# A change to a kernel

A Trainium2 kernel in Tile for eight cores. Each change is traced through the code before it is run; then its result is given, and at the end why.

## The inputs

From the reference program:

~~~python
kernel_name = 'mk_seq_postln_d1_jaxref_r8_bbdcb9'
~~~

The reference program's inputs, by name, type and shape, before any split over the cores:

~~~text
L0_attn_x: bfloat16 [1, 1024, 256]
L0_attn_wq: bfloat16 [2048, 256]
L0_attn_wk: bfloat16 [512, 256]
L0_attn_wv: bfloat16 [512, 256]
L0_attn_wo: bfloat16 [256, 2048]
L0_attn_q_gamma: bfloat16 [128]
L0_attn_k_gamma: bfloat16 [128]
L0_ffn_sw1: bfloat16 [2, 256, 176]
L0_ffn_sb1: bfloat16 [2, 176]
L0_ffn_sw2: bfloat16 [2, 176, 256]
L0_ffn_sb2: bfloat16 [2, 256]
L0_ffn_rw1: bfloat16 [32, 256, 176]
L0_ffn_rb1: bfloat16 [32, 176]
L0_ffn_rw2: bfloat16 [32, 176, 256]
L0_ffn_rb2: bfloat16 [32, 256]
L0_ffn_router_w: bfloat16 [256, 32]
L0_ffn_router_b: bfloat16 [32]
~~~

## The kernel

This version passes the check below.

~~~python
from contextlib import ExitStack
import concourse.bass as bass
import concourse.tile as tile
from concourse import mybir
BF = mybir.dt.bfloat16
F16 = mybir.dt.float16
F32 = mybir.dt.float32
ACT = mybir.ActivationFunctionType
ALU = mybir.AluOpType
AX = mybir.AxisListType
ENG = mybir.EngineType
T = 1024
D = 256
HD = 128
NB = 8
NE = 32
HID = 176
RT = 44
NT = 47
CAP = 50.0
EPS_QK = 1e-6
EPS_LN = 1e-5
GROUPS = [list(range(8))]
LATE = 7
PIECES = 4
ORDER = [3, 7, 6, 5, 4, 2, 1, 0]
def input_shard_spec():
    r = ("core_a", "core_b", "hbm")
    kv = ("core_a", "core_b")
    return {
        "L0_attn_wq": (r, None),
        "L0_attn_wk": (kv, None),
        "L0_attn_wv": (kv, None),
        "L0_attn_wo": (None, r),
    }
def kernel(tc, ins, outs):
    nc = tc.nc
    x = ins["L0_attn_x"][0]
    wq, wk, wv, wo = (ins["L0_attn_" + n] for n in ("wq", "wk", "wv", "wo"))
    qg, kg = ins["L0_attn_q_gamma"], ins["L0_attn_k_gamma"]
    sw1, sb1, sw2, sb2 = (ins["L0_ffn_" + n] for n in ("sw1", "sb1", "sw2", "sb2"))
    rw1, rb1, rw2, rb2 = (ins["L0_ffn_" + n] for n in ("rw1", "rb1", "rw2", "rb2"))
    rtw, rtb = ins["L0_ffn_router_w"], ins["L0_ffn_router_b"]
    out = outs[0][0]
    mm = nc.tensor.matmul
    act = nc.scalar.activation
    V = nc.vector
    G = nc.gpsimd
    S = nc.sync
    with ExitStack() as top:
        cp = top.enter_context(tc.sbuf_pool(name="const", bufs=1))
        wp = top.enter_context(tc.sbuf_pool(name="work", bufs=2))
        sp = top.enter_context(tc.sbuf_pool(name="small", bufs=4))
        x_sb = cp.tile([128, NB, D], BF, name="x_sb")
        wqk_sb = cp.tile([128, 4, D], BF, name="wqk_sb")
        wo_sb = cp.tile([128, 2, D], BF, name="wo_sb")
        gam = cp.tile([128, 2], BF, name="gam")
        x_own = cp.tile([128, D], BF, name="x_own")
        xr = x.rearrange("(b p) d -> p b d", p=128)
        S.dma_start(out=x_sb[:, 0:2, :], in_=xr[:, 0:2, :])
        nc.scalar.dma_start(out=wqk_sb[:, 2, :], in_=wk[:, :])
        S.dma_start(out=x_sb[:, 2:4, :], in_=xr[:, 2:4, :])
        nc.scalar.dma_start(out=wqk_sb[:, 0:2, :], in_=wq.rearrange("(h p) d -> p h d", p=128))
        S.dma_start(out=x_sb[:, 4:6, :], in_=xr[:, 4:6, :])
        nc.scalar.dma_start(out=wqk_sb[:, 3, :], in_=wv[:, :])
        S.dma_start(out=x_sb[:, 6:8, :], in_=xr[:, 6:8, :])
        S.dma_start(out=gam[:, 0:1], in_=qg.rearrange("(p o) -> p o", o=1))
        S.dma_start(out=gam[:, 1:2], in_=kg.rearrange("(p o) -> p o", o=1))
        S.dma_start(out=wo_sb[:], in_=wo.rearrange("(c p) h -> p c h", p=128))
        pid = S.partition_id()
        S.dma_start(out=x_own[:], in_=x.rearrange("(p s) d -> s p d", s=8)[bass.ds(pid, 1), :, :].rearrange("o p d -> (o p) d"))
        rw_b = cp.tile([128, 2, NE], BF, name="rw_b")
        rb_b = cp.tile([1, NE], BF, name="rb_b")
        b1_b = cp.tile([128, 48], BF, name="b1_b")
        b2x = cp.tile([128, D], BF, name="b2x")
        b2s = cp.tile([2, D], BF, name="b2s")
        G.memset(b2x[:], 0.0)
        G.memset(b1_b[:], 0.0)
        w1 = cp.tile([128, 2, NE * HID], BF, name="w1")
        w1s = cp.tile([128, 2, 2 * HID], BF, name="w1s")
        w2 = cp.tile([128, NT, D], BF, name="w2")
        w1v = w1.rearrange("p k (e h) -> p k e h", h=HID)
        r1v = rw1.rearrange("e (k p) h -> p k e h", p=128)
        for k in range(2):
            S.dma_start(out=w1s[:, k, :].rearrange("p (e h) -> p e h", h=HID),
                        in_=sw1.rearrange("e (k p) h -> p k e h", p=128)[:, k, :, :])
        for k in range(2):
            S.dma_start(out=w1v[:, k, :, :], in_=r1v[:, k, :, :])
        s2v = sw2.rearrange("e r d -> (e r) d")
        S.dma_start(out=w2[:, 44:46, :], in_=s2v[0:256, :].rearrange("(t p) d -> p t d", p=128))
        S.dma_start(out=w2[0:96, 46, :], in_=s2v[256:352, :])
        S.dma_start(out=rw_b[:], in_=rtw.rearrange("(k p) e -> p k e", p=128))
        S.dma_start(out=rb_b[:], in_=rtb.rearrange("(o e) -> o e", o=1))
        r2v = rw2.rearrange("e r d -> (e r) d").rearrange("(p t) d -> p t d", t=RT)
        for t0 in range(0, RT, 22):
            S.dma_start(out=w2[:, t0:t0 + 22, :], in_=r2v[:, t0:t0 + 22, :])
        S.dma_start(out=b1_b[:, 0:RT], in_=rb1.rearrange("e h -> (e h)").rearrange("(p t) -> p t", t=RT))
        sbf = sb1.rearrange("e h -> (e h)")
        S.dma_start(out=b1_b[:, 44:46], in_=sbf[0:256].rearrange("(t p) -> p t", p=128))
        S.dma_start(out=b1_b[0:96, 46:47], in_=sbf[256:352].rearrange("(p o) -> p o", o=1))
        S.dma_start(out=b2x.rearrange("(e r) d -> e r d", r=4)[:, 0, :], in_=rb2[:, :])
        S.dma_start(out=b2s[:], in_=sb2[:, :])
        id_b = cp.tile([128, 128], BF, name="id_b")
        id_h = cp.tile([128, 128], F16, name="id_h")
        maskl = cp.tile([128, 128], BF, name="maskl")
        maskp = cp.tile([128, 128], F16, name="maskp")
        ones_b = cp.tile([128, 128], BF, name="ones_b")
        zsel = cp.tile([128, 240], BF, name="zsel")
        b1 = cp.tile([128, 48], F32, name="b1")
        gg = cp.tile([128, 1], F32, name="gg")
        epsq = cp.tile([128, 1], F32, name="epsq")
        epsk = cp.tile([128, 1], F32, name="epsk")
        epsl = cp.tile([128, 1], F32, name="epsl")
        half2 = cp.tile([2, 128], BF, name="half2")
        warm = cp.tile([128, 512], BF, name="warm")
        xT = cp.tile([128, 2, T], BF, name="xT")
        wT = cp.tile([128, 2, 4, 128], BF, name="wT")
        woT = cp.tile([128, 2, D], BF, name="woT")
        qT = cp.tile([128, 2, T], BF, name="qT")
        kT = cp.tile([128, T], BF, name="kT")
        v_sb = cp.tile([128, NB, 128], BF, name="v_sb")
        cq = cp.tile([128, 2, NB], F32, name="cq")
        recv = cp.tile([128, 8, D], BF, name="recv")
        def affine(o, pattern, cmp, fill, base, cm):
            G.affine_select(out=o, in_=o, pattern=pattern, compare_op=cmp, fill=fill, base=base, channel_multiplier=cm)
        with tc.collective(replica_groups=GROUPS, shared_outs=[recv[:]], sems=3) as cc, \
                tc.manual_schedule(engines={ENG.PE, ENG.Activation, ENG.DVE, ENG.Pool}), ExitStack() as work:
            V.memset(warm[:], 0.0)
            V.memset(id_b[:], 1.0)
            V.memset(epsq[:], EPS_QK * HD * CAP * CAP)
            V.memset(epsk[:], EPS_QK)
            V.memset(epsl[:], EPS_LN)
            V.memset(maskl[:], 0.0)
            V.memset(maskp[:], 0.0)
            V.memset(ones_b[:], 1.0)
            V.memset(id_h[:], 1.0)
            V.memset(half2[:], 0.5)
            affine(id_b[:], [[-1, 128]], ALU.is_equal, 0.0, 0, 1)
            affine(id_h[:], [[-1, 128]], ALU.is_equal, 0.0, 0, 1)
            affine(maskl[:], [[-1, 128]], ALU.is_ge, -1e30, 0, 1)
            affine(maskp[:], [[-1, 128]], ALU.is_ge, -1000.0, 0, 1)
            G.memset(zsel[:], 0.0)
            def acopy(o, i):
                act(o, i, ACT.Copy)
            nc.scalar.preload_act_table_set("natural_log_exp_and_others")
            pa = work.enter_context(tc.psum_pool(name="pa", bufs=1))
            pre = tc.psum_pool(name="pp", bufs=2)
            pp = pre.__enter__()
            def bank(name, shape, dt):
                return pa.tile(shape, dt, name=name, bufs=2 if name == "tp" else 1)
            def pbank(name, shape, dt):
                return pp.tile(shape, dt, name=name, bufs=2) if name in "ka" else bank(name, shape, dt)
            wps = pbank("k", [128, 512], F32)
            for _ in range(4):
                mm(wps[:], lhsT=warm[:, 0:128], rhs=warm[:], start=True, stop=True)
            sqk = cp.tile([128, T], BF, name="sqk")
            sqq = cp.tile([128, 2, T], BF, name="sqq")
            lnk = cp.tile([128, T], F32, name="lnk")
            rkb = cp.tile([128, T], F32, name="rkb")
            lnq = cp.tile([128, 2, NB], F32, name="lnq")
            def x_transpose(b0, name, copy):
                ps = pbank(name, [128, 2, 256], BF)
                for k in range(2):
                    for j in range(2):
                        nc.tensor.transpose(ps[:, k, 128 * j:128 * j + 128], x_sb[:, b0 + j, 128 * k:128 * k + 128], id_b[:])
                copy(xT[:, :, 128 * b0:128 * b0 + 256], ps[:])
            def w_transpose(j0, n, name, copy):
                ps = pbank(name, [128, 2, n, 128], BF)
                for k in range(2):
                    for j in range(n):
                        nc.tensor.transpose(ps[:, k, j, :], wqk_sb[:, j0 + j, 128 * k:128 * k + 128], id_b[:])
                copy(wT[:, :, j0:j0 + n, :], ps[:])
            def cs(c):
                return slice(512 * c, 512 * c + 512)
            def proj(c, j, name):
                ps = pbank(name, [128, 512], F32)
                for k in range(2):
                    mm(ps[:], lhsT=wT[:, k, j, :], rhs=xT[:, k, cs(c)], start=(k == 0), stop=(k == 1))
                return ps
            def k_sum(c, name):
                ps = pbank(name, [128, 512], F32)
                mm(ps[:], lhsT=ones_b[:], rhs=sqk[:, cs(c)], start=True, stop=True)
                return ps
            def k_ln(c):
                act(lnk[:, cs(c)], ss_ps[c][:], ACT.Ln, bias=epsk[:], scale=1.0 / HD)
            def k_exp(c):
                act(rkb[:, cs(c)], lnk[:, cs(c)], ACT.Exp, scale=-0.5)
            def k_scale(c):
                V.scalar_tensor_tensor(kT[:, cs(c)], k_ps[c][:], gg[:], rkb[:, cs(c)], op0=ALU.mult, op1=ALU.mult)
            def q_square(c, h, eng):
                eng.tensor_tensor(sqq[:, h, cs(c)], qT[:, h, cs(c)], qT[:, h, cs(c)], op=ALU.mult)
            def q_ss(c, h):
                for j in range(4 * c, 4 * c + 4):
                    mm(ss_q[:, h, j:j + 1], lhsT=sqq[:, h, 128 * j:128 * j + 128], rhs=ones_b[:, 0:1], start=True, stop=True)
            k_ps, ss_ps = {}, {}
            x_transpose(0, "a", V.tensor_copy)
            w_transpose(2, 1, "tp", V.tensor_copy)
            x_transpose(2, "a", acopy)
            w_transpose(0, 2, "tp", V.tensor_copy)
            x_transpose(4, "o", V.tensor_copy)
            x_transpose(6, "misc", V.tensor_copy)
            k_ps[0] = proj(0, 2, "k")
            act(sqk[:, cs(0)], k_ps[0][:], ACT.Square)
            w_transpose(3, 1, "tp", V.tensor_copy)
            V.tensor_tensor(gg[:], gam[:, 0:1], gam[:, 1:2], op=ALU.mult)
            q00 = proj(0, 0, "a")
            V.tensor_copy(qT[:, 0, cs(0)], q00[:])
            q_square(0, 0, G)
            k_ps[1] = proj(1, 2, "k")
            act(sqk[:, cs(1)], k_ps[1][:], ACT.Square)
            q01 = proj(0, 1, "a")
            V.tensor_copy(qT[:, 1, cs(0)], q01[:])
            q_square(0, 1, G)
            ss_ps[0] = k_sum(0, "tp")
            k_ln(0)
            q10 = proj(1, 0, "o")
            acopy(qT[:, 0, cs(1)], q10[:])
            q11 = proj(1, 1, "misc")
            V.tensor_copy(qT[:, 1, cs(1)], q11[:])
            ss_ps[1] = k_sum(1, "tp")
            k_exp(0)
            k_ln(1)
            q_square(1, 0, V)
            q_square(1, 1, V)
            k_exp(1)
            k_scale(0)
            v_ps = [pbank("tp", [128, 4, 128], F32), pbank("tp", [128, 4, 128], F32)]
            def v_proj(c):
                for j in range(4 * c, 4 * c + 4):
                    for k in range(2):
                        mm(v_ps[c][:, j % 4, :], lhsT=xT[:, k, 128 * j:128 * j + 128], rhs=wT[:, k, 3, :], start=(k == 0), stop=(k == 1))
            ss_q = pbank("o", [128, 2, NB], F32)
            v_proj(0)
            q_ss(0, 0)
            q_ss(0, 1)
            q_ss(1, 0)
            q_ss(1, 1)
            act(lnq[:], ss_q[:], ACT.Ln, bias=epsq[:], scale=CAP * CAP)
            act(cq[:], lnq[:], ACT.Exp, scale=-0.5)
            nc.scalar.preload_act_table(ACT.Tanh)
            k_scale(1)
            pre.__exit__(None, None, None)
            ps_pool = tc.psum_pool(name="ps_s", bufs=2)
            ps_s = ps_pool.__enter__()
            v_proj(1)
            for c in range(2):
                V.tensor_copy(v_sb[:, 4 * c:4 * c + 4, :], v_ps[c][:])
            ps = pbank("misc", [128, 2, 2, 128], BF)
            for h in range(2):
                for c in range(2):
                    nc.tensor.transpose(ps[:, h, c, :], wo_sb[:, c, 128 * h:128 * h + 128], id_b[:])
            V.tensor_copy(woT[:].rearrange("p h d -> p (h d)"), ps[:].rearrange("p h c d -> p (h c d)"))
            V.tensor_reduce(zsel[:, 112:128], id_b[:].rearrange("p (r a) -> p a r", a=16), axis=AX.X, op=ALU.max)
            total = {s_: 0 for s_ in cc.sems}
            st = {}
            def scores(i, h):
                n = 128 * (i + 1)
                if h == 0:
                    st[i] = dict(t=wp.tile([128, 2, T], F16, name="t_", bufs=4))
                s = ps_s.tile([128, T], F32, name="s", bufs=2)
                for c0 in range(0, n, 512):
                    c1 = min(n, c0 + 512)
                    mm(s[:, c0:c1], lhsT=qT[:, h, 128 * i:128 * i + 128], rhs=kT[:, c0:c1], start=True, stop=True)
                mm(s[:, n - 128:n], lhsT=id_b[:], rhs=maskl[:], start=False, stop=True, skip_group_check=True)
                act(st[i]["t"][:, h, 0:n], s[:, 0:n], ACT.Tanh, scale=cq[:, h, i:i + 1])
            def rowmax(i):
                n = 128 * (i + 1)
                t_ = st[i]["t"]
                m = st[i]["m"] = sp.tile([128, 2], F32, name="m")
                src, w, f = t_, n, 0
                while w >= 256 and f < 3:
                    dst = wp.tile([128, 2, w // 2], F16, name="fold%d" % f)
                    V.tensor_tensor(dst[:], src[:, :, 0:w // 2], src[:, :, w // 2:w], op=ALU.max)
                    src, w, f = dst, w // 2, f + 1
                V.tensor_reduce(m[:], src[:, :, 0:w], axis=AX.X, op=ALU.max, negate=True)
            def shift(i):
                n = 128 * (i + 1)
                t_, m = st[i]["t"], st[i]["m"]
                V.tensor_scalar(t_[:, 0, 0:n], t_[:, 0, 0:n], m[:, 0:1], None, op0=ALU.add)
                if i >= 2:
                    G.tensor_scalar(t_[:, 1, 0:n], t_[:, 1, 0:n], 1.0, m[:, 1:2], op0=ALU.mult, op1=ALU.add)
                else:
                    V.tensor_scalar(t_[:, 1, 0:n], t_[:, 1, 0:n], m[:, 1:2], None, op0=ALU.add)
            def probs(i, h):
                d = st[i]
                if h == 0:
                    d["p"] = wp.tile([128, 2, NB, 128], BF, name="pT", bufs=3)
                for j0 in range(0, i + 1, 4):
                    j1 = min(i + 1, j0 + 4)
                    tp = bank("tp", [128, 4, 128], F32)
                    for j in range(j0, j1):
                        mm(tp[:, j - j0, :], lhsT=d["t"][:, h, 128 * j:128 * j + 128], rhs=id_h[:], start=True, stop=(j < i))
                        if j == i:
                            mm(tp[:, j - j0, :], lhsT=maskp[:], rhs=id_h[:], start=False, stop=True)
                    act(d["p"][:, h, j0:j1, :], tp[:, 0:j1 - j0, :], ACT.Exp, scale=CAP)
            def pv(i, name="o"):
                d = st[i]
                d["o"] = bank(name, [128, 260], F32)
                for j in range(i + 1):
                    mm(d["o"][:, 0:256], lhsT=v_sb[:, j, :], rhs=d["p"][:, :, j, :], start=(j == 0), stop=(j == i))
                for h in range(2):
                    for j in range(i + 1):
                        mm(d["o"][:, 256 + h:257 + h], lhsT=d["p"][:, h, j, :], rhs=ones_b[:, 0:1], start=(j == 0), stop=(j == i))
            def out_t(i):
                d = st[i]
                d["oT"] = wp.tile([128, 2, 128], BF, name="oT")
                V.tensor_copy(d["oT"][:].rearrange("p h q -> p (h q)"), d["o"][:, 0:256])
                d["rs"] = sp.tile([128, 2], F32, name="rs")
                V.reciprocal(d["rs"][:], d["o"][:, 256:258])
            def late_t(i):
                d = st[i]
                d["oT"] = wp.tile([128, 2, 128], BF, name="oT")
                d["rs"] = sp.tile([128, 2], F32, name="rs")
                V.reciprocal(d["rs"][:], d["o"][:, 256:258])
                acopy(d["oT"][:].rearrange("p h q -> p (h q)"), d["o"][:, 0:256])
            def out_proj(i, pr):
                for h in range(2):
                    mm(pr[:, h, :], lhsT=st[i]["oT"][:, h, :], rhs=woT[:, h, :], start=True, stop=True)
                st[i]["pr"] = pr
            def out_scale(i):
                d = st[i]
                d["tmp"] = wp.tile([128, D], F32, name="tmp")
                V.tensor_scalar(d["tmp"][:], d["pr"][:, 0, :], d["rs"][:, 0:1], None, op0=ALU.mult)
            def late_scale(i):
                d = st[i]
                d["tmp"] = wp.tile([128, D], F32, name="tmp")
                act(d["tmp"][:], d["pr"][:, 0, :], ACT.Copy, scale=d["rs"][:, 0:1])
            def out_send(i, sem):
                d = st[i]
                part = wp.tile([128, D], BF, name="part", bufs=8)
                V.scalar_tensor_tensor(part[:], d["pr"][:, 1, :], d["rs"][:, 1:2], d["tmp"][:], op0=ALU.mult, op1=ALU.add)
                total[sem] += cc.remote_dma_broadcast_einops(recv[:, i, :], part[:], remote_sem=sem, rearrange="R (a S) c -> S (R a) c")
            def spin(ps, n):
                for _ in range(n):
                    mm(ps[:, 0:128], lhsT=warm[:, 0:128], rhs=warm[:, 0:128], start=True, stop=True)
            def gather(acc, blocks, sem):
                cc.wait_inc(sem, total[sem], acquire=[recv[:, i, :] for i in blocks])
                for i in blocks:
                    mm(acc[:], lhsT=zsel[:, 112 - 16 * i:240 - 16 * i], rhs=recv[:, i, :], start=False, stop=(i == ORDER[-1]))
            def nth(k):
                return ORDER[k] if 0 <= k < NB else None
            for k in range(LATE):
                pt, pm, pe, po = nth(k), nth(k - 1), nth(k - 2), nth(k - 3)
                if pe is not None:
                    probs(pe, 0)
                    if pe < 4:
                        probs(pe, 1)
                scores(pt, 0)
                if po is not None:
                    pv(po)
                if pe is not None and pe >= 4:
                    probs(pe, 1)
                scores(pt, 1)
                if pm is not None:
                    rowmax(pm)
                if po is not None:
                    out_t(po)
                if pm is not None:
                    shift(pm)
                if po is not None:
                    out_proj(po, bank("misc", [128, 2, D], F32))
                    out_scale(po)
                    out_send(po, cc.sems[0])
            b4, b2, b1_, b0 = ORDER[4:]
            sa, sb, sc = cc.sems
            probs(b2, 0)
            probs(b2, 1)
            scores(b0, 0)
            scores(b0, 1)
            ps_pool.__exit__(None, None, None)
            pd = work.enter_context(tc.psum_pool(name="pd", bufs=1))
            def prbank():
                return pd.tile([128, 2, D], F32, name="pr", bufs=2)
            pv(b4, "o")
            rowmax(b1_)
            shift(b1_)
            late_t(b4)
            probs(b1_, 0)
            probs(b1_, 1)
            out_proj(b4, prbank())
            rowmax(b0)
            shift(b0)
            pv(b2, "misc")
            late_scale(b4)
            out_send(b4, sa)
            late_t(b2)
            probs(b0, 0)
            probs(b0, 1)
            pv(b1_, "o")
            out_proj(b2, prbank())
            late_t(b1_)
            late_scale(b2)
            out_send(b2, sa)
            pv(b0, "misc")
            out_proj(b1_, prbank())
            late_t(b0)
            late_scale(b1_)
            out_send(b1_, sb)
            acc = pd.tile([128, D], F32, name="acc")
            sp_ps = pd.tile([128, 512], F32, name="sp")
            mm(acc[:], lhsT=id_b[:], rhs=x_own[:], start=True, stop=False)
            out_proj(b0, prbank())
            late_scale(b0)
            out_send(b0, sc)
            gather(acc, ORDER[:-2], sa)
            nc.scalar.preload_act_table_set("natural_log_exp_and_others")
            G.tensor_copy(b1[:, 0:RT], b1_b[:, 0:RT])
            G.tensor_scalar(b1[:, RT:NT], b1_b[:, RT:NT], 0.5, 0.0, op0=ALU.mult, op1=ALU.add)
            spin(sp_ps, 4)
            gather(acc, ORDER[-2:-1], sb)
            spin(sp_ps, 4)
            gather(acc, ORDER[-1:], sc)
            spin(sp_ps, 16)
            def ln_stats(src_ps):
                bs = sp.tile([128, 6], F32, name="bs")
                V.bn_stats(bs[:], src_ps)
                mv = sp.tile([128, 2], F32, name="mv")
                V.bn_aggr(mv[:], bs[:])
                lnv = sp.tile([128, 1], F32, name="lnv")
                act(lnv[:], mv[:, 1:2], ACT.Ln, bias=epsl[:])
                rstd = sp.tile([128, 1], F32, name="rstd")
                act(rstd[:], lnv[:], ACT.Exp, scale=-0.5)
                return mv[:, 0:1], rstd[:]
            def ln_apply(dst, src_ps, stats):
                V.tensor_scalar(dst, src_ps, stats[0], stats[1], op0=ALU.subtract, op1=ALU.mult)
            x1 = cp.tile([128, D], F32, name="x1")
            xhl = cp.tile([128, 2, D], BF, name="xhl")
            xt = cp.tile([128, 2, 2, 128], BF, name="xt")
            stats = ln_stats(acc[:])
            ln_apply(xhl[:, 0, :], acc[:], stats)
            ln_apply(x1[:], acc[:], stats)
            V.tensor_tensor(xhl[:, 1, :], x1[:], xhl[:, 0, :], op=ALU.subtract)
            def x1_transpose(v):
                ps = tbank([128, 2, 128], BF, "rt", 2)
                for k in range(2):
                    nc.tensor.transpose(ps[:, k, :], xhl[:, v, 128 * k:128 * k + 128], id_b[:])
                act(xt[:, v], ps[:], ACT.Copy)
            work.close()
            pb = work.enter_context(tc.psum_pool(name="pb", bufs=1))
            def tbank(shape, dt, name="up", bufs=5):
                return pb.tile(shape, dt, name=name, bufs=bufs)
            hr = cp.tile([128, 48, 128], BF, name="hr")
            hg = cp.tile([128, RT, 128], BF, name="hg")
            w1t = w1.rearrange("p k (m t) -> p k t m", t=RT)
            def up(u, eng):
                nt = 4 if u < 11 else 3
                ps = tbank([128, 4, 128], F32)
                for c in range(nt):
                    t = 4 * u + c
                    mr = 96 if t == 46 else 128
                    for k in range(2):
                        lhsT = w1t[:, k, t, :] if u < 11 else w1s[:, k, 128 * c:128 * c + mr]
                        mm(ps[0:mr, c, :], lhsT=lhsT, rhs=xt[:, 0, k, :], start=(k == 0), stop=(k == 1))
                for c in range(nt):
                    t = 4 * u + c
                    mr = 96 if t == 46 else 128
                    if eng is V:
                        V.tensor_scalar(hr[0:mr, t, :], ps[0:mr, c, :], b1[0:mr, t:t + 1], 0.0, op0=ALU.add, op1=ALU.max)
                    else:
                        act(hr[0:mr, t, :], ps[0:mr, c, :], ACT.Relu, bias=b1[0:mr, t:t + 1], scale=1.0 if u < 11 else 0.5)
            def gate_mul(u):
                V.tensor_tensor(hg[:, 4 * u:4 * u + 4, :], hr[:, 4 * u:4 * u + 4, :], gT[:].unsqueeze(1).to_broadcast([128, 4, 128]), op=ALU.mult)
            def down(u, last=False):
                nt = 4 if u < 11 else 3
                for c in range(nt):
                    t = 4 * u + c
                    rows = 96 if t == 46 else 128
                    src = hg if u < 11 else hr
                    mm(y[:], lhsT=src[0:rows, t, :], rhs=w2[0:rows, t, :], start=False, stop=(last and c == nt - 1))
            x1_transpose(0)
            up(11, None)
            up(0, V)
            x1_transpose(1)
            up(1, None)
            lg = tbank([128, NE], F32, "rt", 2)
            for v in range(2):
                for k in range(2):
                    mm(lg[:], lhsT=xt[:, v, k, :], rhs=rw_b[:, k, :], start=(v == 0 and k == 0), stop=False)
            mm(lg[:], lhsT=ones_b[0:1, :], rhs=rb_b[:], start=False, stop=True)
            v8 = sp.tile([128, 8], F32, name="v8")
            V.max(out=v8[:], in_=lg[:])
            ls = sp.tile([128, NE], F32, name="ls")
            V.tensor_scalar(ls[:], lg[:], v8[:, 0:1], None, op0=ALU.subtract)
            t6 = sp.tile([128, 1], F32, name="t6")
            V.tensor_tensor(t6[:], v8[:, 5:6], v8[:, 0:1], op=ALU.subtract)
            ex = sp.tile([128, NE], F32, name="ex")
            act(ex[:], ls[:], ACT.Exp)
            up(2, None)
            gw = sp.tile([128, NE], F32, name="gw")
            gs = sp.tile([128, 1], F32, name="gs")
            V.scalar_tensor_tensor(gw[:], ls[:], t6[:], ex[:], op0=ALU.is_ge, op1=ALU.mult, accum_out=gs[:])
            gr = sp.tile([128, 1], F32, name="gr")
            V.reciprocal(gr[:], gs[:])
            g4 = sp.tile([128, NE, 4], BF, name="g4")
            V.tensor_scalar(g4[:], gw[:].unsqueeze(2).to_broadcast([128, NE, 4]), gr[:], None, op0=ALU.mult)
            up(3, V)
            y = pb.tile([128, D], F32, name="y", bufs=1)
            for v in range(2):
                mm(y[:], lhsT=id_b[:], rhs=xhl[:, v, :], start=(v == 0), stop=False)
            down(11)
            up(4, None)
            gt_ps = tbank([128, 128], BF, "rt", 2)
            nc.tensor.transpose(gt_ps[:], g4[:].rearrange("p e r -> p (e r)"), id_b[:])
            gT = cp.tile([128, 128], BF, name="gT")
            act(gT[:], gt_ps[:], ACT.Copy)
            up(5, V)
            up(6, None)
            mm(y[:], lhsT=gT[:], rhs=b2x[:], start=False, stop=False)
            for u in (0, 1, 2, 3):
                gate_mul(u)
            up(7, V)
            down(0)
            down(1)
            up(8, None)
            down(2)
            down(3)
            for u in (4, 5, 6):
                gate_mul(u)
            up(9, V)
            down(4)
            up(10, None)
            for u in (7, 8, 9, 10):
                gate_mul(u)
            mm(y[:], lhsT=half2[:], rhs=b2s[:], start=False, stop=False)
            for u in (5, 6, 7, 8, 9):
                down(u)
            down(10, last=True)
            o_fin = cp.tile([128, D], BF, name="o_fin")
            ln_apply(o_fin[:], y[:], ln_stats(y[:]))
        allo = cp.tile([128, 8, D], BF, name="allo")
        outr = out.rearrange("(p s) d -> p s d", s=8)
        step = 128 // PIECES
        with tc.collective(replica_groups=GROUPS, shared_outs=[allo[:]], sems=PIECES) as cc:
            parts = [slice(step * c, step * c + step) for c in range(PIECES)]
            incs = [cc.remote_dma_broadcast_einops(allo[p], o_fin[p], remote_sem=sem, repeat="R p f -> S p R f")
                    for p, sem in zip(parts, cc.sems)]
            for p, sem, inc in zip(parts, cc.sems, incs):
                cc.wait_inc(sem, inc, acquire=[allo[p]])
        for c, p in enumerate(parts):
            (nc.scalar if c % 2 else S).dma_start(out=outr[p], in_=allo[p])
~~~

## The check

Each version is built for the chip and then run in the instruction-level simulator with its race detector on. The run must end, and the outputs must be finite and agree with the reference within bounds. A version can fail by a data race, a semaphore race, a deadlock, NaN or inf, wrong values, a read of memory that it has not written, or a refusal by the build. The simulator fills memory that was never written with NaN and refuses most reads of bytes that still belong to an earlier tile. Tile gives a tile its slot at its first write; tiles of one tag take their slots in the order in which the code first writes them, while other ready work may be reordered; a deadlock over slots is found when the kernel is built. The race detector takes semaphore waits and drains, with what follows from them, as order. Queue order serves between TensorE's matmuls and transposes, except in the row-tile case below; on another engine it does not order a compute instruction's write after an earlier compute instruction's read, whatever the distance. It also counts as data races, when nothing orders them, two engines on one PSUM bank and 32-partition quadrant, reads included; two matmuls from different row tiles of one tiling mode into one bank and quadrant; and two Pool instructions in which different Q7 cores both read or both write the same 16 partitions, the cores being counted from each operand's start partition. A wait on an engine's compute instruction covers its earlier compute instructions. Most reads of SBUF or PSUM bytes last written under another tensor's name are refused, padding included.

## Change 1, to the kernel above

~~~diff
--- before.py
+++ after.py
@@ -105,7 +105,7 @@
         maskl = cp.tile([128, 128], BF, name="maskl")
         maskp = cp.tile([128, 128], F16, name="maskp")
         ones_b = cp.tile([128, 128], BF, name="ones_b")
-        zsel = cp.tile([128, 240], BF, name="zsel")
+        zsel = cp.tile([128, 16], BF, name="zsel")
         b1 = cp.tile([128, 48], F32, name="b1")
         gg = cp.tile([128, 1], F32, name="gg")
         epsq = cp.tile([128, 1], F32, name="epsq")
@@ -113,6 +113,10 @@
         epsl = cp.tile([128, 1], F32, name="epsl")
         half2 = cp.tile([2, 128], BF, name="half2")
         warm = cp.tile([128, 512], BF, name="warm")
+        cen = cp.tile([128, 384], BF, name="cen")
+        mhalf = cp.tile([128, 1], F32, name="mhalf")
+        mean1 = cp.tile([128, 128], BF, name="mean1")
+        x_ownT = cp.tile([128, 2, 128], BF, name="x_ownT")
         xT = cp.tile([128, 2, T], BF, name="xT")
         wT = cp.tile([128, 2, 4, 128], BF, name="wT")
         woT = cp.tile([128, 2, D], BF, name="woT")
@@ -134,12 +138,15 @@
             V.memset(maskp[:], 0.0)
             V.memset(ones_b[:], 1.0)
             V.memset(id_h[:], 1.0)
+            V.memset(mhalf[:], -0.5)
             V.memset(half2[:], 0.5)
+            V.memset(cen[:], -1.0 / D)
+            V.memset(mean1[:], 1.0 / D)
             affine(id_b[:], [[-1, 128]], ALU.is_equal, 0.0, 0, 1)
             affine(id_h[:], [[-1, 128]], ALU.is_equal, 0.0, 0, 1)
             affine(maskl[:], [[-1, 128]], ALU.is_ge, -1e30, 0, 1)
             affine(maskp[:], [[-1, 128]], ALU.is_ge, -1000.0, 0, 1)
-            G.memset(zsel[:], 0.0)
+            affine(cen[:, 128:256], [[-1, 128]], ALU.not_equal, 1.0 - 1.0 / D, 0, 1)
             def acopy(o, i):
                 act(o, i, ACT.Copy)
             nc.scalar.preload_act_table_set("natural_log_exp_and_others")
@@ -245,12 +252,16 @@
             v_proj(1)
             for c in range(2):
                 V.tensor_copy(v_sb[:, 4 * c:4 * c + 4, :], v_ps[c][:])
-            ps = pbank("misc", [128, 2, 2, 128], BF)
+            ps = pbank("misc", [128, 2, D], F32)
             for h in range(2):
                 for c in range(2):
-                    nc.tensor.transpose(ps[:, h, c, :], wo_sb[:, c, 128 * h:128 * h + 128], id_b[:])
-            V.tensor_copy(woT[:].rearrange("p h d -> p (h d)"), ps[:].rearrange("p h c d -> p (h c d)"))
-            V.tensor_reduce(zsel[:, 112:128], id_b[:].rearrange("p (r a) -> p a r", a=16), axis=AX.X, op=ALU.max)
+                    mm(ps[:, h, :], lhsT=wo_sb[:, c, 128 * h:128 * h + 128], rhs=cen[:, 128 - 128 * c:384 - 128 * c], start=(c == 0), stop=(c == 1))
+            V.tensor_copy(woT[:], ps[:])
+            ps = pbank("o", [128, 2, 128], BF)
+            for c in range(2):
+                nc.tensor.transpose(ps[:, c, :], x_own[:, 128 * c:128 * c + 128], id_b[:])
+            V.tensor_copy(x_ownT[:], ps[:])
+            V.tensor_reduce(zsel[:], id_b[:].rearrange("p (r a) -> p a r", a=16), axis=AX.X, op=ALU.max)
             total = {s_: 0 for s_ in cc.sems}
             st = {}
             def scores(i, h):
@@ -336,7 +347,8 @@
             def gather(acc, blocks, sem):
                 cc.wait_inc(sem, total[sem], acquire=[recv[:, i, :] for i in blocks])
                 for i in blocks:
-                    mm(acc[:], lhsT=zsel[:, 112 - 16 * i:240 - 16 * i], rhs=recv[:, i, :], start=False, stop=(i == ORDER[-1]))
+                    for k in range(2):
+                        mm(acc[k][:, 16 * i:16 * i + 16], lhsT=recv[:, i, 128 * k:128 * k + 128], rhs=zsel[:], start=False, stop=True, skip_group_check=True)
             def nth(k):
                 return ORDER[k] if 0 <= k < NB else None
             for k in range(LATE):
@@ -396,9 +408,13 @@
             late_t(b0)
             late_scale(b1_)
             out_send(b1_, sb)
-            acc = pd.tile([128, D], F32, name="acc")
+            acc2 = pd.tile([128, 2, 128], F32, name="acc")
+            acc = [acc2[:, k, :] for k in range(2)]
+            for k in range(2):
+                for c in range(2):
+                    c0 = 128 - 128 * c + 128 * k
+                    mm(acc[k], lhsT=cen[:, c0:c0 + 128], rhs=x_ownT[:, c, :], start=(c == 0), stop=(c == 1))
             sp_ps = pd.tile([128, 512], F32, name="sp")
-            mm(acc[:], lhsT=id_b[:], rhs=x_own[:], start=True, stop=False)
             out_proj(b0, prbank())
             late_scale(b0)
             out_send(b0, sc)
@@ -410,31 +426,25 @@
             gather(acc, ORDER[-2:-1], sb)
             spin(sp_ps, 4)
             gather(acc, ORDER[-1:], sc)
-            spin(sp_ps, 16)
+            spin(sp_ps, 4)
             def ln_stats(src_ps):
                 bs = sp.tile([128, 6], F32, name="bs")
                 V.bn_stats(bs[:], src_ps)
                 mv = sp.tile([128, 2], F32, name="mv")
                 V.bn_aggr(mv[:], bs[:])
-                lnv = sp.tile([128, 1], F32, name="lnv")
-                act(lnv[:], mv[:, 1:2], ACT.Ln, bias=epsl[:])
                 rstd = sp.tile([128, 1], F32, name="rstd")
-                act(rstd[:], lnv[:], ACT.Exp, scale=-0.5)
+                ve = sp.tile([128, 1], F32, name="ve")
+                V.tensor_scalar(ve[:], mv[:, 1:2], EPS_LN, None, op0=ALU.add)
+                G.tensor_tensor(rstd[:], ve[:], mhalf[:], op=ALU.pow)
                 return mv[:, 0:1], rstd[:]
             def ln_apply(dst, src_ps, stats):
                 V.tensor_scalar(dst, src_ps, stats[0], stats[1], op0=ALU.subtract, op1=ALU.mult)
-            x1 = cp.tile([128, D], F32, name="x1")
-            xhl = cp.tile([128, 2, D], BF, name="xhl")
+            x1T = cp.tile([128, 2, 128], F32, name="x1T")
             xt = cp.tile([128, 2, 2, 128], BF, name="xt")
-            stats = ln_stats(acc[:])
-            ln_apply(xhl[:, 0, :], acc[:], stats)
-            ln_apply(x1[:], acc[:], stats)
-            V.tensor_tensor(xhl[:, 1, :], x1[:], xhl[:, 0, :], op=ALU.subtract)
-            def x1_transpose(v):
-                ps = tbank([128, 2, 128], BF, "rt", 2)
-                for k in range(2):
-                    nc.tensor.transpose(ps[:, k, :], xhl[:, v, 128 * k:128 * k + 128], id_b[:])
-                act(xt[:, v], ps[:], ACT.Copy)
+            sq = cp.tile([128, 2, 128], BF, name="sq")
+            ln1 = cp.tile([128, 128], F32, name="ln1")
+            r1 = cp.tile([128, 128], F32, name="r1")
+            act(sq[:], acc2[:], ACT.Square)
             work.close()
             pb = work.enter_context(tc.psum_pool(name="pb", bufs=1))
             def tbank(shape, dt, name="up", bufs=5):
@@ -445,12 +455,12 @@
             def up(u, eng):
                 nt = 4 if u < 11 else 3
                 ps = tbank([128, 4, 128], F32)
-                for c in range(nt):
+                pairs = [(k, c) for k in range(2) for c in range(nt)] if u == 11 else [(k, c) for c in range(nt) for k in range(2)]
+                for k, c in pairs:
                     t = 4 * u + c
                     mr = 96 if t == 46 else 128
-                    for k in range(2):
-                        lhsT = w1t[:, k, t, :] if u < 11 else w1s[:, k, 128 * c:128 * c + mr]
-                        mm(ps[0:mr, c, :], lhsT=lhsT, rhs=xt[:, 0, k, :], start=(k == 0), stop=(k == 1))
+                    lhsT = w1t[:, k, t, :] if u < 11 else w1s[:, k, 128 * c:128 * c + mr]
+                    mm(ps[0:mr, c, :], lhsT=lhsT, rhs=xt[:, 0, k, :], start=(k == 0), stop=(k == 1), skip_group_check=True)
                 for c in range(nt):
                     t = 4 * u + c
                     mr = 96 if t == 46 else 128
@@ -467,10 +477,20 @@
                     rows = 96 if t == 46 else 128
                     src = hg if u < 11 else hr
                     mm(y[:], lhsT=src[0:rows, t, :], rhs=w2[0:rows, t, :], start=False, stop=(last and c == nt - 1))
-            x1_transpose(0)
+            var = tbank([128, 128], F32, "rt", 2)
+            for k in range(2):
+                mm(var[:], lhsT=mean1[:], rhs=sq[:, k, :], start=(k == 0), stop=(k == 1))
+            sp_ps = tbank([128, 512], F32)
+            spin(sp_ps, 8)
+            act(ln1[:], var[:], ACT.Ln, bias=epsl[:])
+            act(r1[:], ln1[:], ACT.Exp, scale=-0.5)
+            for k in range(2):
+                V.tensor_tensor(xt[:, 0, k, :], acc[k], r1[:], op=ALU.mult)
             up(11, None)
+            for k in range(2):
+                V.tensor_tensor(x1T[:, k, :], acc[k], r1[:], op=ALU.mult)
+            V.tensor_tensor(xt[:, 1], x1T[:], xt[:, 0], op=ALU.subtract)
             up(0, V)
-            x1_transpose(1)
             up(1, None)
             lg = tbank([128, NE], F32, "rt", 2)
             for v in range(2):
@@ -495,8 +515,9 @@
             V.tensor_scalar(g4[:], gw[:].unsqueeze(2).to_broadcast([128, NE, 4]), gr[:], None, op0=ALU.mult)
             up(3, V)
             y = pb.tile([128, D], F32, name="y", bufs=1)
-            for v in range(2):
-                mm(y[:], lhsT=id_b[:], rhs=xhl[:, v, :], start=(v == 0), stop=False)
+            for k in range(2):
+                for v in range(2):
+                    mm(y[:, 128 * k:128 * k + 128], lhsT=xt[:, v, k, :], rhs=id_b[:], start=(v == 0), stop=False, skip_group_check=True)
             down(11)
             up(4, None)
             gt_ps = tbank([128, 128], BF, "rt", 2)
~~~

### Trace

1. Hunks in order.
 - `zsel` shrinks from 240 to 16 columns.
 - New SBUF tiles: `cen` [128,384], `mhalf`, `mean1` [128,128], `x_ownT` [128,2,128].
 - New memsets; the `zsel` memset goes; one new `affine` acts on `cen[:, 128:256]`.
 - `woT` now comes from matmuls against `cen` (tag `misc`, F32 [128,2,256], 2 KiB). `x_ownT` comes from transposes (tag `o`).
 - `gather` writes 16-column slices of `acc[k]`, with `start=False`.
 - `acc` becomes two 128-column halves of `acc2` [128,2,128] F32, seeded by four matmuls.
 - `ln_stats` uses a Pool `pow`. The first layer norm moves to a transposed form with `sq`, `ln1`, `r1`, `x1T`.
 - After `work.close()`: `var` on tag `rt`, a new `sp_ps` on tag `up`, and reads of `acc[k]`.
 - `up(11)` runs k outer and c inner. `y` is seeded per 128-column half.

2. `cen` contents. The memset gives -1/256 everywhere. The affine keeps p-j != 0 and fills the diagonal of columns 128..255 with 1-1/256. For `woT`, c=0 takes columns 128:384 (diagonal block, then constant) and c=1 takes 0:256 (constant, then diagonal block). Their sum is wo transposed and centred over D. For the seed, `c0 = 128 - 128 * c + 128 * k` gives 128, 0, 256, 128 for (k,c) = (0,0), (0,1), (1,0), (1,1). The diagonal block is used exactly where k equals c, so the algebra is right.

3. `woT` accumulation. For h=0, c=0 starts and c=1 adds at once; then h=1 starts. The h=1 start clears h=0's written bits, but nothing accumulates into h=0 afterwards, so `V.tensor_copy(woT[:], ps[:])` reads complete data. Sequential groups in one bank are harmless.

4. `zsel` and `x_ownT`. `V.tensor_reduce(zsel[:], ...)` writes all 16 columns, so the removed memset leaves nothing unwritten. `x_own` is filled by a DMA before its transposes, and the copy fills all of `x_ownT`. Shapes in `gather`: lhsT [128,128], rhs [128,16], output [128,16] at column 16*i. Over the eight blocks the slices cover columns 0..127 of each half.

5. Does the seed survive until `gather` adds to it? `acc2` is 256 fp32 per partition, 1 KiB, and a PSUM tile is padded to one bank, so both halves share one 2 KiB bank. The Trainium skill's PSUM page states that a `first_mm` matmul clears the written bits, not the data, of the whole bank on the quadrants it writes, and that a later matmul without it overwrites where the bit is clear. All outputs here span 128 partitions, hence all four quadrants. By hand:
 - k=0, c=0, start: all 512 bits cleared, columns 0..127 written, their bits set.
 - k=0, c=1: adds on 0..127. Half 0 holds centred x.
 - k=1, c=0, start: all 512 bits cleared again, so half 0 keeps data with clear bits; 128..255 written, bits set.
 - k=1, c=1: adds on 128..255.

6. `gather` then runs with `start=False`. First trip i=3: k=0 writes columns 48..63, bits clear, so it overwrites and the residual x is lost; k=1 writes 176..191, bits set, so it adds. A middle trip, i=4, does the same at 64..79 and 192..207. The last, i=0, overwrites 0..15 and adds at 128..143. Each 16-column slice of half 0 receives one matmul only, so no later trip restores anything. Feature rows 0..127 of x + attention become attention alone. The spins go to a different bank and do not set these bits. `skip_group_check=True` cannot keep the bits set.

7. `up(11)` with k outer. Pairs: (0,0), (0,1), (0,2), (1,0), (1,1), (1,2), all into `ps` [128,4,128] F32, one bank. The starts of c=1 and c=2 each clear the bank. After (0,2) the set bits are columns 256..383, on the quadrants of 96 rows (c=2 covers t=46, mr=96). c=0's bits were cleared by c=1's start. On quadrants 0..2, c=1's bits are cleared by c=2; quadrant 3 of c=1 keeps its bits. So (1,0) overwrites the k=0 product on all rows and (1,1) on partitions 0..95. The shared-expert hidden values lose half their contraction there. A second wrong result, from the same rule.

8. `y` seed. k=0: v=0 starts, v=1 adds on 0..127. k=1: v=0 starts and clears the bank. `down(11)` then writes `y[:]` over 256 columns with `start=False`; by the PSUM page's rule for the chip, its first matmul overwrites columns 0..127, dropping the x1 residual there. The 96-row operand in `down` is only the contraction, so it changes nothing. A third loss.

9. `acc` after `work.close()`. `pb` takes 5 + 2 + 1 = 8 banks, so it must reuse the banks of `pd`, and `acc[k]` is still read by `V.tensor_tensor(xt[:, 0, k, :], acc[k], r1[:], ...)` and again for `x1T`. Could a new tile take the bank first? A tile's release depends on all its accessors, so a tile on that bank waits for those reads. `var`, `sp_ps`, `up(11)`, `up(0)` and `up(1)` need only some of the eight banks. If a slot needed before the reads were mapped onto `acc`'s bank, a cycle would follow, since the reads need `r1`, which needs `var`. The bank map is not in the printed lines, so this remains an open possibility.

10. Remaining arithmetic. With a centred sum, the mean over D of `sq` is the variance, and `mean1` of 1/256 broadcasts it to all partitions. `act(sq[:], acc2[:], ACT.Square)` and Ln/Exp read legal PSUM or SBUF operands. The Pool `pow` in `ln_stats` has both inputs in SBUF, so no PSUM rule is touched. The Trainium skill does not say whether Pool offers `pow`. Everything lost in steps 6 to 8 is replaced by finite data: the variance stays positive, so NaN is not expected.

11. Weighing. The bit-clearing fault is in program order on TensorE and holds on every schedule, in three places, with losses far above rounding: half the features lose the residual, before both normalisations. The slot question of step 9 is only possible, and would show at build time if its bank map were unfavourable. The forecast is a run that ends with finite but wrong outputs.

Verdict before the run: it gives wrong values (chance of passing: 17 in 100).

### Result

The version deadlocked.

~~~text
concourse.bass_interp.DeadlockException: Deadlock detected!
Core 0, ins I-893, BassTilePoolBoundary (release boundary of pool pd) from kernel.py::448 deadlocked waiting for instruction I-926, InstTensorTensor from kernel.py::491 to complete in instruction I-893
Core 0, ins I-893, BassTilePoolBoundary (release boundary of pool pd) from kernel.py::448 deadlocked waiting for instruction I-914, InstTensorTensor from kernel.py::488 to complete in instruction I-893
Core 0, ins I-893, BassTilePoolBoundary (release boundary of pool pd) from kernel.py::448 deadlocked waiting for instruction I-927, InstTensorTensor from kernel.py::491 to complete in instruction I-893
Core 0, ins I-893, BassTilePoolBoundary (release boundary of pool pd) from kernel.py::448 deadlocked waiting for instruction I-915, InstTensorTensor from kernel.py::488 to complete in instruction I-893
Core 0, ins I-895, BassTilePoolBoundary (alloc boundary of pool pb) from kernel.py::449 deadlocked waiting for instruction I-893, BassTilePoolBoundary (release boundary of pool pd) from kernel.py::448 to complete in instruction I-895
Core 0, ins I-901, InstMatmult from kernel.py::482 deadlocked waiting for instruction I-895, BassTilePoolBoundary (alloc boundary of pool pb) from kernel.py::449 to complete in instruction I-901
Core 0, ins I-902, InstMatmult from kernel.py::482 deadlocked waiting for instruction I-895, BassTilePoolBoundary (alloc boundary of pool pb) from kernel.py::449 to complete in instruction I-902
Core 0, ins I-902, InstMatmult from kernel.py::482 deadlocked waiting for instruction I-901, InstMatmult from kernel.py::482 to start in instruction I-902
Core 0, ins I-904, InstMatmult from kernel.py::346 deadlocked w
~~~

## Trying a fix

Step 9 suspected a cycle by bank map; the message shows one through whole pools. I-893, the release boundary of pd (448), waits for the V.tensor_tensor reads of acc[k] at 488 (I-914, I-915) and 491 (I-926, I-927). I-895, the alloc boundary of pb (449), waits for I-893, and matmuls I-901 and I-902 (482), the two that write var, wait for I-895. Those reads need r1, from var. Taking var from pb below work.close() set it off. The I-904 line is cut. The repair must finish every acc read before the close; with all eight banks taken, var goes to idle tag "o" and the spins to the open sp_ps. Hidden behind it are the cleared bits of steps 5 to 8: one full-width zero start per affected bank cures acc, up(11) and y.

~~~diff
--- before.py
+++ after.py
@@ -411,8 +411,9 @@
             acc2 = pd.tile([128, 2, 128], F32, name="acc")
             acc = [acc2[:, k, :] for k in range(2)]
+            mm(acc2[:].rearrange("p k q -> p (k q)"), lhsT=warm[:, 0:128], rhs=warm[:, 0:256], start=True, stop=True)
             for k in range(2):
                 for c in range(2):
                     c0 = 128 - 128 * c + 128 * k
-                    mm(acc[k], lhsT=cen[:, c0:c0 + 128], rhs=x_ownT[:, c, :], start=(c == 0), stop=(c == 1))
+                    mm(acc[k], lhsT=cen[:, c0:c0 + 128], rhs=x_ownT[:, c, :], start=False, stop=True, skip_group_check=True)
             sp_ps = pd.tile([128, 512], F32, name="sp")
             out_proj(b0, prbank())
@@ -446,4 +447,14 @@
             r1 = cp.tile([128, 128], F32, name="r1")
             act(sq[:], acc2[:], ACT.Square)
+            var = bank("o", [128, 128], F32)
+            for k in range(2):
+                mm(var[:], lhsT=mean1[:], rhs=sq[:, k, :], start=(k == 0), stop=(k == 1))
+            spin(sp_ps, 8)
+            act(ln1[:], var[:], ACT.Ln, bias=epsl[:])
+            act(r1[:], ln1[:], ACT.Exp, scale=-0.5)
+            for k in range(2):
+                V.tensor_tensor(xt[:, 0, k, :], acc[k], r1[:], op=ALU.mult)
+            for k in range(2):
+                V.tensor_tensor(x1T[:, k, :], acc[k], r1[:], op=ALU.mult)
             work.close()
             pb = work.enter_context(tc.psum_pool(name="pb", bufs=1))
@@ -456,4 +467,6 @@
                 nt = 4 if u < 11 else 3
                 ps = tbank([128, 4, 128], F32)
+                if u == 11:
+                    mm(ps[:].rearrange("p c m -> p (c m)"), lhsT=warm[:, 0:128], rhs=warm[:], start=True, stop=True)
                 pairs = [(k, c) for k in range(2) for c in range(nt)] if u == 11 else [(k, c) for c in range(nt) for k in range(2)]
                 for k, c in pairs:
@@ -461,5 +474,5 @@
                     mr = 96 if t == 46 else 128
                     lhsT = w1t[:, k, t, :] if u < 11 else w1s[:, k, 128 * c:128 * c + mr]
-                    mm(ps[0:mr, c, :], lhsT=lhsT, rhs=xt[:, 0, k, :], start=(k == 0), stop=(k == 1), skip_group_check=True)
+                    mm(ps[0:mr, c, :], lhsT=lhsT, rhs=xt[:, 0, k, :], start=(k == 0 and u < 11), stop=(k == 1), skip_group_check=True)
                 for c in range(nt):
                     t = 4 * u + c
@@ -478,16 +491,5 @@
                     src = hg if u < 11 else hr
                     mm(y[:], lhsT=src[0:rows, t, :], rhs=w2[0:rows, t, :], start=False, stop=(last and c == nt - 1))
-            var = tbank([128, 128], F32, "rt", 2)
-            for k in range(2):
-                mm(var[:], lhsT=mean1[:], rhs=sq[:, k, :], start=(k == 0), stop=(k == 1))
-            sp_ps = tbank([128, 512], F32)
-            spin(sp_ps, 8)
-            act(ln1[:], var[:], ACT.Ln, bias=epsl[:])
-            act(r1[:], ln1[:], ACT.Exp, scale=-0.5)
-            for k in range(2):
-                V.tensor_tensor(xt[:, 0, k, :], acc[k], r1[:], op=ALU.mult)
             up(11, None)
-            for k in range(2):
-                V.tensor_tensor(x1T[:, k, :], acc[k], r1[:], op=ALU.mult)
             V.tensor_tensor(xt[:, 1], x1T[:], xt[:, 0], op=ALU.subtract)
             up(0, V)
@@ -516,7 +518,8 @@
             up(3, V)
             y = pb.tile([128, D], F32, name="y", bufs=1)
+            mm(y[:], lhsT=warm[:, 0:128], rhs=warm[:, 0:256], start=True, stop=False)
             for k in range(2):
                 for v in range(2):
-                    mm(y[:, 128 * k:128 * k + 128], lhsT=xt[:, v, k, :], rhs=id_b[:], start=(v == 0), stop=False, skip_group_check=True)
+                    mm(y[:, 128 * k:128 * k + 128], lhsT=xt[:, v, k, :], rhs=id_b[:], start=False, stop=False, skip_group_check=True)
             down(11)
             up(4, None)
~~~

Every read of acc[k] now precedes work.close(), and its inputs need only pa, pd and SBUF, so the pd release waits for nothing in pb. PSUM stays at eight banks, since tag "o" is reused after late_t(b1_). The zero matmuls set the bits on all columns, so later matmuls add. Remaining risks are the group checker with partial outputs and the untested Pool pow or bf16 tolerance, hidden by the deadlock; both look smaller than the faults removed. Chance of passing: 82 in 100.

The patched version passed the check.

The run confirms that the cycle is gone and that the order up to the close builds and gives right values; it was not run on a chip. The patch cures the fault. The three zero starts were not run alone, so the need for each is unproven. It gives up issuing `up(11)` before the two `x1T` multiplications and adds three zero matmuls. The paragraph before the patch says that every `acc` read must finish before the close, which is stricter than the cycle requires: with `var` on tag `o`, the two `x1T` reads need nothing from `pb`. A version that leaves them below the close was not run. Tag `misc`, idle after `late_t(b0)`, could also hold `var`.

## Why change 1 failed

The deciding rule comes from the message: a closed pool is released as a unit, after every access to its tiles, later ones in the code included, and by default a pool opened in its place waits for that release. By default, an access below the close is therefore allowed only if nothing it waits for comes from the new pool.

In the passing kernel before the change, the same close was safe because every `acc` read preceded it; below the close the transposes read `xhl`, an SBUF tile, and nothing read `acc`.

On a chip. The build stops while the instructions are being ordered, so no program exists and nothing reaches a chip.

The trace in hindsight. Step 9 reached the place and let it go. It made the cycle depend on "If a slot needed before the reads were mapped onto `acc`'s bank" and called the bank map unprinted, as if slots passed singly from a closed pool to a new one. No map was needed: `work.close()` stands above reads of a `pd` tile, and their source `var` is a tile of the pool opened after it. Its own count of eight banks left `pb` no room beside `pd`.

Step 11 then ranked this as merely possible, below a fault that needs a finished build.

The bit clearing of steps 5 to 8 holds by the PSUM rule of the Trainium skill, but was never run. The patched version has none of the three losses: each affected bank gets one start that covers every column used later, and the matmuls after it only add.

To carry over. When a change moves work past a pool's close, list every later read or write of that pool's tiles and trace what it waits for. If any of that comes from a pool opened in the freed space, the two boundaries by default wait on each other.
